# A change to a kernel

A Trainium2 kernel in raw Bass. Each change is traced through the code before it is run; then its result is given, and at the end why.

## The inputs

From the reference program:

~~~python
kernel_name = 'mk_decoder_preln_d1_seqx_r4_88b04d'
~~~

The reference program's inputs, by name, type and shape:

~~~text
x: float32 [4, 512, 256]
ctx_1024: float32 [4, 1601, 256]
L0_attn_wq: float32 [256, 256]
L0_attn_bq: float32 [256]
L0_attn_wk: float32 [256, 256]
L0_attn_bk: float32 [256]
L0_attn_wv: float32 [256, 256]
L0_attn_bv: float32 [256]
L0_attn_wo: float32 [256, 256]
L0_attn_bo: float32 [256]
L0_attn_gamma: float32 [256]
L0_attn_beta: float32 [256]
L0_xattn_Wq: float32 [256, 256]
L0_xattn_Wk: float32 [256, 256]
L0_xattn_Wv: float32 [256, 256]
L0_xattn_Wo: float32 [256, 256]
L0_ffn_gate_w: float32 [8, 256]
L0_ffn_w1: float32 [8, 256, 256]
L0_ffn_b1: float32 [8, 256]
L0_ffn_w2: float32 [8, 256, 256]
L0_ffn_b2: float32 [8, 256]
L0_ffn_w3: float32 [8, 256, 256]
L0_ffn_b3: float32 [8, 256]
L0_ffn_sw1: float32 [512, 256]
L0_ffn_sw2: float32 [512, 256]
L0_ffn_sw3: float32 [256, 512]
~~~

## The kernel

This version passes the check below. Parts that the changes do not touch are left out, as marked.

~~~python
import numpy as np
import concourse.bass as bass
from concourse import mybir
F32 = mybir.dt.float32
BF16 = mybir.dt.bfloat16
I32 = mybir.dt.int32
ACT = mybir.ActivationFunctionType
ALU = mybir.AluOpType
AX = mybir.AxisListType
ds = bass.ds
P = 128
B, S, D = 4, 512, 256
SK = 1601
HEADS, HD = 16, 16
TOK = B * S
TILES = TOK // P
KC = D // P
SKP = 1664
XT = (SK + P - 1) // P
XLAST = SK - (XT - 1) * P
KB = 401
KB0 = [0, KB, 2 * KB, SK - KB]
ST = S // P
GROUPS = 16
PARTS = 3
ROWS = 6 * HD
Q_PART = [0, 1, 2, 0, 1, 0]
K_PART = [0, 0, 0, 1, 1, 2]
EXPERTS, HID, INNER = 8, 256, 512
LN_EPS = 1e-5
SCALE = HD ** -0.5
DEN_LOW, DEN_HIGH = 1e-25, 1e25
class Arena:
    def __init__(self, tensor, words):
        self.t, self.words = tensor, words
    def at(self, off, shape, dt=F32):
        n = int(np.prod(shape))
        w = n if dt != BF16 else (n + 1) // 2
        assert off + w <= self.words, (off, w, self.words)
        v = self.t[:, off:off + w]
        if dt != F32:
            v = v.bitcast(dt)
        if dt == BF16 and 2 * w != n:
            v = v[:, 0:n]
        if len(shape) > 1:
            names = [f"a{i}" for i in range(len(shape))]
            v = v.rearrange(f"p ({' '.join(names)}) -> p {' '.join(names)}", **dict(zip(names, shape)))
        return v, off + w
def build(nc, x, ctxT, w_self, bqk, bv, bo, gamma, beta, w_cross, wo_cross, gate, w13, b13, w2, b2, sw12, sw3,
          ident_in, lower_in, out):
    def dram(name, shape, dt):
        return nc.dram_tensor(name, shape, dt, kind="Internal").ap()
    qk_self = dram("qk_self", (B, 2, PARTS, D, S), BF16)
    q_cross = dram("q_cross", (GROUPS, PARTS, 64, S), BF16)
    k_cross = dram("k_cross", (GROUPS, PARTS, 64, SKP), BF16)
    m_self = dram("m_self", (B, HEADS, S), BF16)
    m_cross = dram("m_cross", (GROUPS, 4, S), BF16)
    WORDS = 52900
    arena = Arena(nc.alloc_sbuf_tensor("arena", [P, WORDS], F32), WORDS)
    xt, o = arena.at(0, (TILES, D))
    o_xn = o
    xn, o = arena.at(o, (TILES, D))
    xT, o = arena.at(o, (KC, TOK))
    ctxn = xT.rearrange("p c t -> p (c t)").rearrange("p (t d) -> p t d", d=D)
    cT, _ = arena.at(o_xn, (GROUPS, S))
    ident, o = arena.at(o, (P,))
    ones, o = arena.at(o, (P,))
    eps, o = arena.at(o, (1,))
    stats, o = arena.at(o, (TILES, 6))
    mv, o = arena.at(o, (TILES, 2))
    std, o = arena.at(o, (TILES,))
    rstd, o = arena.at(o, (TILES,))
    low, o = arena.at(o, (GROUPS,))
    high, o = arena.at(o, (GROUPS,))
    good, o = arena.at(o, (4,))
    flag, o = arena.at(o, (2,), I32)
    turned, o = arena.at(o, (2, S))
    recip, o = arena.at(o, (2, 16))
    normed, o = arena.at(o, (2, S))
    back, o = arena.at(o, (2, S))
    o_w = o
    wqk, o = arena.at(o_w, (3, KC, D))
    wo_s, o = arena.at(o, (KC, D))
    wx, o2 = arena.at(o_w, (3, KC, D))
    wox, o2 = arena.at(o2, (4, D))
    o = max(o, o2)
    bqk_sb, o = arena.at(o, (2, KC))
    bo_bc, o = arena.at(o, (D,))
    ga_bc, o = arena.at(o, (D,))
    be_bc, o = arena.at(o, (D,))
    bv_row, o = arena.at(o, (D,))
    base = o
    vself, o = arena.at(base, (TILES, 4, ST, HD))
    qx_s, o = arena.at(o, (2, HEADS, S), BF16)
    kx_s, o = arena.at(o, (2, HEADS, S), BF16)
    kraw, o = arena.at(o, (HEADS, S), BF16)
    o_p = max(o, base + GROUPS * XT * 64 + 8448)
    vcross, o = arena.at(base, (GROUPS, XT, 64))
    o_kx = o
    kx_c, o = arena.at(o, (2, 4, SK + 1), BF16)
    qx_c, o = arena.at(o, (2, 4, S), BF16)
    ctx_sb, oc = arena.at(o_kx, (2, KC, SK))
    assert max(o, oc) <= o_p
    probs, o = arena.at(o_p, (2, 4, S))
    vg, o = arena.at(o, (2, XT, 4, 32))
    parts, _ = arena.at(o_p, (4, PARTS, S), BF16)
    rest, _ = arena.at(o_p + 4 * PARTS * S // 2, (2, S))
    nmax, o = arena.at(o, (2, 16), BF16)
    cxT, _ = arena.at(o_p, (2, KC, P))
    assert o <= WORDS
    w13_sb, o = arena.at(base, (EXPERTS, KC, 2 * HID))
    w2_sb, o = arena.at(o, (EXPERTS, KC, D))
    b13_sb, o = arena.at(o, (EXPERTS, 2 * HID))
    b2_sb, o = arena.at(o, (EXPERTS, D))
    sw12_sb, o = arena.at(o, (KC, 2 * INNER))
    sw3_sb, o = arena.at(o, (INNER // P, D))
    h13, o = arena.at(o, (4, 2 * HID))
    x2, o = arena.at(o, (2, D))
    prod, o = arena.at(o, (2, D))
    act_h, o = arena.at(o, (2, INNER))
    hT, o = arena.at(o, (2, INNER))
    assert o <= WORDS, o
    gate_sb, o = arena.at(o_w, (KC, EXPERTS))
    lower, o = arena.at(o, (EXPERTS, EXPERTS))
    lg, o = arena.at(o, (TILES, EXPERTS))
    mx, o = arena.at(o, (TILES,))
    sc, o = arena.at(o, (TILES, EXPERTS))
    ssum, o = arena.at(o, (TILES,))
    gt, o = arena.at(o, (TILES, EXPERTS * EXPERTS))
    eq, o = arena.at(o, (TILES, EXPERTS * EXPERTS))
    rank, o = arena.at(o, (TILES, EXPERTS))
    sel, o = arena.at(o, (TILES, EXPERTS))
    wgt, o = arena.at(o, (TILES, EXPERTS))
    assert o <= base
    PS = nc.alloc_psum_tensor("psum", [P, 8, 512], F32)
    made = {}
    def sem(name):
        if name not in made:
            made[name] = nc.alloc_semaphore(name)
        return made[name]
    def bc(ap, shape):
        return ap.broadcast_to(shape)
    x_tiles = x.rearrange("(t p) d -> p t d", p=P)
    out_tiles = out.rearrange("(t p) d -> p t d", p=P)
    def sp_first_loads(sp):
        sp.dma_start(ident, ident_in).then_inc(sem("ident_in"), 16)
        for q in range(4):
            sp.dma_start(xt[:, 4 * q:4 * q + 4], x_tiles[:, 4 * q:4 * q + 4]).then_inc(sem(f"x_in{q}"), 16)
        sp.dma_start(wqk, w_self[0:3].rearrange("w (c p) n -> p w c n", p=P)).then_inc(sem("w_self_in"), 16)
        sp.dma_start(wo_s, w_self[3].rearrange("(c p) n -> p c n", p=P)).then_inc(sem("w_self_in"), 16)
        sp.dma_start(bqk_sb, bqk.rearrange("p (w c) -> p w c", w=2)).then_inc(sem("w_self_in"), 16)
        sp.dma_start(bv_row[0:1], bv).then_inc(sem("w_self_in"), 16)
        for dst, src in ((bo_bc, bo), (ga_bc, gamma), (be_bc, beta)):
            sp.dma_start(dst, src.broadcast_to((P, D))).then_inc(sem("w_self_in"), 16)
    W_SELF = 7 * 16
    def dve_norm(v, n, src, ready):
        for t in range(TILES):
            ready(v, t)
            v.bn_stats(stats[:, t], src[:, t]).then_inc(sem("ln_stats"), 1)
        for t in range(TILES):
            v.wait_ge(sem("ln_stats"), TILES * n + t + 1)
            v.bn_aggr(mv[:, t], stats[:, t]).then_inc(sem("ln_var"), 1)
        v.wait_ge(sem("ln_std"), n + 1)
        v.reciprocal(rstd, std).then_inc(sem("ln_rstd"), 1)
        v.wait_ge(sem("ln_rstd"), n + 1)
    def dve_normalise(v, turn, src, dst):
        for t in range(TILES):
            v.tensor_scalar(dst[:, t], src[:, t], mv[:, t, 0:1], rstd[:, t:t + 1], ALU.subtract,
                            ALU.mult).then_inc(sem("ln_out"), 1)
    def act_std(a, n):
        a.wait_ge(sem("ln_var"), TILES * (n + 1))
        a.activation(std, mv[:, :, 1], ACT.Sqrt, bias=eps[:, 0:1]).then_inc(sem("ln_std"), 1)
    def pe_transpose(pe, turn):
        for i in range(8):
            q, c = i // 2, i % 2
            pe.wait_ge(sem("ln_out"), TILES * turn + 4 * q + 4)
            if i >= 4:
                pe.wait_ge(sem("xT"), 8 * turn + i - 3)
            for k in range(4):
                mm = pe.transpose(PS[:, i % 4, P * k:P * k + P], xn[:, 4 * q + k, P * c:P * c + P], ident)
            mm.then_inc(sem("xT_ps"), 1)
    def act_transpose(a, turn):
        for i in range(8):
            q, c = i // 2, i % 2
            a.wait_ge(sem("xT_ps"), 8 * turn + i + 1)
            a.copy(xT[:, c, 512 * q:512 * q + 512], PS[:, i % 4, :]).then_inc(sem("xT"), 1)
    LOT = 2 * 16
    def pe_split(pe, base, its, plan, before=None, after=None):
        with pe.Fori(0, its) as it:
            jobs = plan(it)
            for j, (w, cols, width, bias, _) in enumerate(jobs):
                if before:
                    before(pe, it, j)
                pe.wait_ge(sem("cut_rest"), it * len(jobs) + base + j + 1)
                for c in range(KC):
                    mm = pe.matmul(PS[:, j % 4, 0:width], w(c), cols(c), start=c == 0, stop=c == KC - 1)
                mm.then_inc(sem("cut_ps"), 1)
                if after:
                    after(pe, it, j)
    def act_split(a, base, its, plan, after=None):
        with a.Fori(0, its) as it:
            jobs = plan(it)
            for j, (_, _, width, bias, targets) in enumerate(jobs):
                i = it * len(jobs) + base + j
                a.wait_ge(sem("cut_ps"), i + 1)
                a.wait_ge(sem(f"cut_sent{j % 4}"), it * (len(jobs) // 4 * LOT) + (base // 4 + j // 4 + 1) * LOT)
                a.activation(parts[:, j % 4, 0, 0:width], PS[:, j % 4, 0:width], ACT.Identity,
                             bias=0.0 if bias is None else bias).then_inc(sem("cut_hi"), 1)
                a.wait_ge(sem("cut_rest"), i + 5)
                a.copy(parts[:, j % 4, 1, 0:width], rest[:, j % 2, 0:width]).then_inc(sem("cut_mid"), 1)
                if after:
                    after(a, it, j)
    def dve_split(v, base, its, plan):
        if base == 0:
            v.sem_inc(sem("cut_rest"), 4)
        with v.Fori(0, its) as it:
            jobs = plan(it)
            for j, (_, _, width, bias, _) in enumerate(jobs):
                i = it * len(jobs) + base + j
                v.wait_ge(sem("cut_hi"), i + 1)
                v.scalar_tensor_tensor(rest[:, j % 2, 0:width], PS[:, j % 4, 0:width],
                                       0.0 if bias is None else bias, parts[:, j % 4, 0, 0:width], ALU.add,
# ... lines 223 to 226 left out
    def sp_split(sp, base, its, plan):
        if base == 0:
            for k in range(4):
                sp.sem_inc(sem(f"cut_sent{k}"), LOT)
        with sp.Fori(0, its) as it:
            jobs = plan(it)
            for j, (_, _, width, _, targets) in enumerate(jobs):
                sp.wait_ge(sem("cut_lo"), it * len(jobs) + base + j + 1)
                for p0, p1, dst in targets:
                    sp.dma_start(dst, parts[p0:p1, j % 4, :, 0:width]).then_inc(sem(f"cut_sent{j % 4}"), 16)
    def wait_sent(sp, jobs):
        for k in range(4):
            sp.wait_ge(sem(f"cut_sent{k}"), (jobs // 4 + 1) * LOT)
    def plan_self(it):
        jobs = []
        for half in range(KC):
            for w in range(2):
                rows = qk_self[ds(it, 1), w, :, half * P:half * P + P, :].rearrange("b s p t -> p (b s) t")
                jobs.append((lambda c, w=w, half=half: wqk[:, w, c, half * P:half * P + P],
                             lambda c: xT[:, c, ds(it * S, S)], S, bqk_sb[:, w, half:half + 1],
                             [(0, 64, rows[0:64]), (64, P, rows[64:P])]))
        return jobs
    def two_groups(dst, it, half, lo, width):
        return [(64 * g, 64 * g + 64,
                 dst[ds(it * 4 + 2 * half + g, 1), :, :, lo:lo + width].rearrange("b s p t -> p (b s) t"))
                for g in range(2)]
    def plan_q(it):
        jobs = []
        for b in range(2):
            for half in range(KC):
                jobs.append((lambda c, half=half: wx[:, 0, c, half * P:half * P + P],
                             lambda c, b=b: xT[:, c, ds(it * (2 * S) + b * S, S)], S, None,
                             two_groups(q_cross, it * 2 + b, half, 0, S)))
        return jobs
    def plan_k(it):
        jobs = []
        for b in range(2):
            for half in range(KC):
                for k0 in range(0, SK, KB):
                    n = min(KB, SK - k0)
                    jobs.append((lambda c, half=half: wx[:, 1, c, half * P:half * P + P],
                                 lambda c, b=b, k0=k0, n=n: ctx_sb[:, b, c, k0:k0 + n], n, None,
                                 two_groups(k_cross, it * 2 + b, half, k0, n)))
        return jobs
    J_SELF, J_K, J_Q = 4 * B, 8 * B, 2 * B
    def pe_vself(pe):
        for t in range(TILES):
            bank, off = (t // 2) % 8, (t % 2) * D
            if t == 0:
                pe.wait_ge(sem("v_ones"), 1)
                pe.wait_ge(sem("cut_rest"), 4 + J_SELF)
            for c in range(KC):
                pe.matmul(PS[:, bank, off:off + D], xT[:, c, P * t:P * t + P], wqk[:, 2, c, :], start=c == 0,
                          stop=False)
            mm = pe.matmul(PS[:, bank, off:off + D], ones[0:1, :], bv_row[0:1, :], start=False, stop=True)
            if t % 8 == 7:
                mm.then_inc(sem("vself_ps"), 1)
    def move_vself(e, copy, done, mine):
        for half in range(2):
            e.wait_ge(sem("vself_ps"), half + 1)
            for gh in (2 * mine, 2 * mine + 1):
                for g in range(4):
                    src = PS[32 * gh:32 * gh + 32, 4 * half:4 * half + 4, :].rearrange(
                        "p k (t j g d) -> p (k t) j g d", t=2, j=ST, g=4)[:, :, :, g]
                    dst = vself[32 * g:32 * g + 32, 8 * half:8 * half + 8, gh]
                    copy(dst, src).then_inc(done, 1)
    class Attention:
        def __init__(self, n, kind, shifted):
            self.n, self.kind, self.rows, self.shifted = n, kind, ROWS + shifted, shifted
            self.selfa = kind == "self"
            self.tiles = ST if self.selfa else XT
            self.its = 2 if self.selfa else 8
            self.per = GROUPS // self.its
            self.block = 4 if self.selfa else 1
            self.dmas = (6 if self.selfa else 12) + shifted
        def s(self, name):
            return sem(f"{self.n}_{name}")
        def keys(self, j):
            return P if self.selfa or j < XT - 1 else XLAST
        def k_tile(self, gl, gh, j):
            if self.selfa:
                return kx_s[0:self.rows, gl // 4, 4 * (gl % 4) + gh, P * j:P * j + P]
            return kx_c[0:self.rows, gl % 2, gh, P * j:P * j + self.keys(j)]
        def queries(self, gl, gh):
            if self.selfa:
                t0 = P * (gl % 4) + 32 * gh
                return qx_s[0:self.rows, gl // 4, :, t0:t0 + 32]
            return qx_c[0:self.rows, gl % 2, gh, :]
        def loads(self, sp, it, k, rows_free):
            blocks = self.per // self.block
            blk = it * blocks + k
            sp.wait_ge(rows_free, blk + 1)
            if self.shifted:
                src = m_self[ds(blk, 1)] if self.selfa else m_cross[ds(blk, 1)]
                dst = (qx_s if self.selfa else qx_c)[ROWS:ROWS + 1, k]
                sp.dma_start(dst, src).then_inc(self.s(f"loaded{k}"), 16)
            for w, of in ((0, Q_PART), (1, K_PART)):
                if w and self.selfa:
                    sp.wait_ge(self.s("ordered"), blk + 1)
                for r in range(6):
                    rows, part = slice(HD * r, HD * r + HD), of[r]
                    if self.selfa:
                        dst = kraw[rows] if w else qx_s[rows, k]
                        src = qk_self[ds(blk, 1), w, part].rearrange("b (c d) t -> (b d) c t", d=HD)
                    elif w == 0:
                        dst = qx_c[rows, k]
                        src = q_cross[ds(blk, 1), part].rearrange("b (g d) t -> (b d) g t", d=HD)
                    else:
                        dst = kx_c[rows, k, :, 0:SK]
                        src = k_cross[ds(blk, 1), part, :, 0:SK].rearrange("b (g d) t -> (b d) g t", d=HD)
                    sp.dma_start(dst, src).then_inc(self.s("kraw") if w and self.selfa else self.s(f"loaded{k}"), 16)
        def pool_order(self, pool, it, k):
            pool.wait_ge(self.s("kraw"), it * (2 * 96) + 96 * k + 96)
            pool.wait_ge(self.s("rows_free"), it * 2 + k + 1)
            pool.sem_inc(sem("pool_turn"), 1)
            pool.tensor_copy(kx_s[0:ROWS, k].rearrange("p h (c r) -> p c h r", r=32),
                             kraw[0:ROWS].rearrange("p c (h r) -> p c h r", r=32)).then_inc(self.s("ordered"), 1)
        def sp(self, sp):
            with sp.Fori(0, self.its) as it:
                for k in range(self.per // self.block):
                    self.loads(sp, it, k, self.s("rows_free"))
        def pool(self, pool):
            if self.selfa:
                pool.sem_inc(self.s("ordered"), 1)
            with pool.Fori(0, self.its) as it:
                for gl in range(self.per):
                    if self.selfa and gl % 4 == 0:
                        self.pool_order(pool, it, gl // 4)
                    pool.wait_ge(self.s("u_free"), it * self.per + gl + 1)
                    if self.selfa:
                        src = vself[:, ds(it * self.per + gl, 1)].rearrange("p a h j d -> p (a h) j d")
                        dst = vg[:, gl % 2, 0:ST, :, 0:HD].rearrange("p j h d -> p h j d")
                    else:
                        src = vcross[:, ds(it * self.per + gl, 1)].rearrange("p a j (h d) -> p (a j) h d", h=4)
                        dst = vg[:, gl % 2, :, :, 0:HD]
                    pool.sem_inc(sem("pool_turn"), 1)
                    if self.selfa:
                        pool.tensor_copy(dst, src).then_inc(self.s("values"), 1)
                    else:
                        pool.tensor_copy(dst[:, 0:XT - 1], src[:, 0:XT - 1]).then_inc(self.s("values"), 1)
                        pool.tensor_copy(dst[0:XLAST, XT - 1], src[0:XLAST, XT - 1]).then_inc(self.s("values"), 1)
        def pe(self, pe):
            pe.sem_inc(self.s("rows_free"), 2)
            pe.sem_inc(self.s("weighed"), 2)
            with pe.Fori(0, self.its) as it:
                units = [(gl, j) for gl in range(self.per) for j in range(self.tiles)]
                first = it * len(units)
                for u, (gl, j) in enumerate(units):
                    self.scores(pe, it, first + u, gl, j)
                    if u > 0:
                        self.weigh(pe, it, first + u - 1, u - 1, *units[u - 1])
                self.weigh(pe, it, first + len(units) - 1, len(units) - 1, *units[-1])
        def scores(self, pe, it, u, gl, j):
            if gl % self.block == 0 and j == 0:
                pe.wait_ge(self.s(f"loaded{gl // self.block}"), it * (16 * self.dmas) + 16 * self.dmas)
                if self.selfa:
                    pe.wait_ge(self.s("ordered"), it * 2 + gl // 4 + 2)
            for half in range(2):
                pe.wait_ge(self.s("exp"), u * 2 + half + 1)
                for gh in (2 * half, 2 * half + 1):
                    m = self.keys(j)
                    mm = pe.matmul(PS[0:m, gh, :], self.k_tile(gl, gh, j), self.queries(gl, gh), start=True,
                                   stop=True)
                mm.then_inc(self.s("scores"), 1)
            if gl % self.block == self.block - 1 and j == self.tiles - 1:
                pe.wait_ge(self.s("scores"), u * 2 + 2)
                pe.sem_inc(self.s("rows_free"), 1)
        def weigh(self, pe, it, u, lu, gl, j):
            g = it * self.per + gl
            if j == 0:
                copies = 1 if self.selfa else 2
                pe.wait_ge(self.s("values"), g * copies + copies)
                pe.wait_ge(self.s("u_free"), g + 1)
            pe.wait_ge(self.s("exp"), u * 2 + 4)
            m = self.keys(j)
            for gh in range(4):
                mm = pe.matmul(PS[32 * gh:32 * gh + 32, 4 + gl % 2, :], vg[0:m, gl % 2, j, gh, :],
                               probs[0:m, lu % 2, gh, :], start=j == 0, stop=j == self.tiles - 1)
            mm.then_inc(self.s("weighed"), 1)
        def act(self, a):
            a.sem_inc(self.s("exp"), 2)
            with a.Fori(0, self.its) as it:
                units = [(gl, j) for gl in range(self.per) for j in range(self.tiles)]
                for lu, (gl, j) in enumerate(units):
                    u = it * len(units) + lu
                    m = self.keys(j)
                    for half in range(2):
                        if half == 0:
                            a.wait_ge(self.s("weighed"), u + 1)
                        a.wait_ge(self.s("scores"), u * 2 + half + 1)
                        a.activation(probs[0:m, lu % 2, 2 * half:2 * half + 2], PS[0:m, 2 * half:2 * half + 2, :],
                                     ACT.Exp, scale=SCALE).then_inc(self.s("exp"), 1)
        def dve(self, v):
            steps = 2 if self.selfa else 3
            v.sem_inc(self.s("u_free"), 2)
            if not self.selfa:
                v.sem_inc(self.s("cT"), 2)
            with v.Fori(0, self.its) as it:
                for gl in range(self.per):
                    g = it * self.per + gl
                    b = gl % 2
                    v.wait_ge(self.s("weighed"), g * self.tiles + self.tiles + 2)
                    if not self.selfa:
                        v.wait_ge(self.s("cT"), g + 1)
                    v.transpose(turned[:, b], PS[:, 4 + b, :]).then_inc(self.s("u_free"), 1)
                    v.wait_ge(self.s("u_free"), g + 3)
                    blocks = turned[:, b].rearrange("p (c e) -> p c e", e=32)
                    v.tensor_reduce(low[:, ds(g, 1)], blocks[:, :, HD], AX.X, ALU.min).then_inc(self.s("range"), 1)
                    v.tensor_reduce(high[:, ds(g, 1)], turned[:, b], AX.X, ALU.max,
                                    apply_absolute_value=True).then_inc(self.s("range"), 1)
                    v.reciprocal(recip[:, b], blocks[:, :, HD]).then_inc(self.s("recip"), 1)
                    v.wait_ge(self.s("recip"), g + 1)
                    r = bc(recip[:, b].unsqueeze(2), (P, 16, HD))
                    if self.selfa:
                        dst = ctxn[:, ds(g, 1)].rearrange("p a (c e) -> p (a c) e", e=HD)
                        v.tensor_tensor(dst, blocks[:, :, 0:HD], r, ALU.mult).then_inc(self.s("normed"), 1)
                    else:
                        dst = normed[:, b].rearrange("p (c e) -> p c e", e=32)[:, :, 0:HD]
                        v.tensor_tensor(dst, blocks[:, :, 0:HD], r, ALU.mult).then_inc(self.s("normed"), 1)
                        v.wait_ge(self.s("normed"), g + 1)
                        v.transpose(back[:, b], normed[:, b]).then_inc(self.s("back"), 1)
                        v.wait_ge(self.s("back"), g + 1)
                        v.tensor_copy(cT[:, ds(g, 1)].rearrange("p a n -> p (a n)"), back[:, b]) \
                            .then_inc(self.s("cT"), 1)
        def dve_check(self, v, n):
            v.wait_ge(self.s("range"), 2 * GROUPS)
            v.tensor_reduce(good[:, 0:1], low, AX.X, ALU.min).then_inc(sem(f"{n}_step"), 1)
            v.tensor_reduce(good[:, 1:2], high, AX.X, ALU.max).then_inc(sem(f"{n}_step"), 1)
            v.wait_ge(sem(f"{n}_step"), 2)
            v.tensor_scalar(good[:, 2:3], good[:, 0:1], DEN_LOW, None, ALU.is_ge).then_inc(sem(f"{n}_step"), 1)
            v.wait_ge(sem(f"{n}_step"), 3)
            v.scalar_tensor_tensor(good[:, 3:4], good[:, 1:2], DEN_HIGH, good[:, 2:3], ALU.is_le,
                                   ALU.mult).then_inc(sem(f"{n}_good"), 1)
            v.wait_ge(sem(f"{n}_count"), 1)
            v.tensor_scalar(flag[0:1, 0:1], PS[0:1, 6, 0:1], P - 0.5, None, ALU.is_le).then_inc(sem(f"{n}_flag"), 1)
        def pe_check(self, pe, n):
            pe.wait_ge(sem(f"{n}_good"), 1)
            pe.matmul(PS[0:1, 6, 0:1], good[:, 3:4], ones[:, 0:1], start=True, stop=True).then_inc(sem(f"{n}_count"), 1)
    class Maxima:
        def __init__(self, n, att):
            self.n, self.a = n, att
        def sp(self, sp):
            a = self.a
            with sp.Fori(0, a.its) as it:
                for k in range(a.per // a.block):
                    a.loads(sp, it, k, a.s("rows_free"))
                    for gl in range(k * a.block, (k + 1) * a.block):
                        g = it * a.per + gl
                        sp.wait_ge(a.s("max"), g * 16 + 16)
                        for gh in range(4):
                            if a.selfa:
                                for q in range(4):
                                    dst = m_self[ds(it * (a.per // 4) + k, 1)].rearrange(
                                        "b (qt q) (t r) -> b q r qt t", q=4, r=32)[:, q, :, :, 4 * (gl % 4) + gh]
                                    sp.dma_start(dst.rearrange("b r qt -> (b r) qt"),
                                                 nmax[32 * q:32 * q + 32, gl % 2, 4 * gh:4 * gh + 4]) \
                                        .then_inc(a.s(f"max_out{gl % 2}"), 16)
                            else:
                                dst = m_cross[ds(g, 1), gh].rearrange("b (qt p) -> (b p) qt", p=P)
                                sp.dma_start(dst, nmax[:, gl % 2, 4 * gh:4 * gh + 4]).then_inc(a.s(f"max_out{gl % 2}"), 16)
            per_group = 16 * (16 if a.selfa else 4)
            for p in range(2):
                sp.wait_ge(a.s(f"max_out{p}"), (GROUPS // 2 + 1) * per_group)
        def pe(self, pe):
            a = self.a
            pe.sem_inc(a.s("rows_free"), 2)
            with pe.Fori(0, a.its) as it:
                for gl in range(a.per):
                    if gl % a.block == 0:
                        pe.wait_ge(a.s(f"loaded{gl // a.block}"), it * (16 * a.dmas) + 16 * a.dmas)
                        if a.selfa:
                            pe.wait_ge(a.s("ordered"), it * 2 + gl // 4 + 2)
                    for gh in range(4):
                        for qt in range(4):
                            i = (it * a.per + gl) * 16 + gh * 4 + qt
                            pe.wait_ge(a.s("max_read"), i + 1)
                            if a.selfa:
                                for q in range(4):
                                    t0 = P * (gl % 4) + 32 * gh
                                    mm = pe.matmul(PS[32 * q:32 * q + 32, 4 * (qt % 2), :],
                                                   qx_s[0:ROWS, gl // 4, 4 * qt + q, t0:t0 + 32],
                                                   kx_s[0:ROWS, gl // 4, 4 * (gl % 4) + gh, :], start=True, stop=True)
                            else:
                                for k in range(4):
                                    mm = pe.matmul(PS[:, 4 * (qt % 2) + k, 0:KB],
                                                   qx_c[0:ROWS, gl % 2, gh, P * qt:P * qt + P],
                                                   kx_c[0:ROWS, gl % 2, gh, KB0[k]:KB0[k] + KB], start=True,
                                                   stop=True)
                            mm.then_inc(a.s("max_ps"), 1)
                    if gl % a.block == a.block - 1:
                        pe.wait_ge(a.s("max_ps"), (it * a.per + gl) * 16 + 16)
                        pe.sem_inc(a.s("rows_free"), 1)
        def dve(self, v):
            a = self.a
            nb, wd = (1, S) if a.selfa else (4, KB)
            v.sem_inc(a.s("max_read"), 2)
            per_group = 16 * (16 if a.selfa else 4)
            for p in range(2):
                v.sem_inc(a.s(f"max_out{p}"), per_group)
            with v.Fori(0, a.its) as it:
                for gl in range(a.per):
                    g = it * a.per + gl
                    v.wait_ge(a.s(f"max_out{gl % 2}"), it * (a.per // 2 * per_group) + (gl // 2 + 1) * per_group)
                    for gh in range(4):
                        for qt in range(4):
                            v.wait_ge(a.s("max_ps"), g * 16 + gh * 4 + qt + 1)
                            b0 = 4 * (qt % 2)
                            v.tensor_reduce(good[:, gh:gh + 1], PS[:, b0:b0 + nb, 0:wd], AX.XY, ALU.max,
                                            negate=True).then_inc(a.s("max_read"), 1)
                            v.wait_ge(a.s("max_read"), g * 16 + gh * 4 + qt + 3)
                            v.tensor_copy(nmax[:, gl % 2, 4 * gh + qt:4 * gh + qt + 1], good[:, gh:gh + 1]) \
                                .then_inc(a.s("max"), 1)
    A_self, A_cross = Attention("sa", "self", 0), Attention("ca", "cross", 0)
    again = {}
    for kind, n in (("self", "s"), ("cross", "c")):
        again[kind] = (Maxima(f"{n}m", Attention(f"{n}m", kind, 0)), Attention(f"{n}b", kind, 1))
    def redo(eng, name, kind, n):
        mx_, at_ = again[kind]
        eng.wait_ge(sem(f"{n}_flag"), 1)
        bad = eng.value_load(flag[0:1, 0:1], min_val=0, max_val=1)
        with eng.If(bad):
            if name == "sp":
                mx_.sp(eng)
                eng.wait_ge(sem(f"{n}_ones"), 1)
                at_.sp(eng)
            elif name == "pe":
                mx_.pe(eng)
                eng.wait_ge(mx_.a.s("max_read"), GROUPS * 16 + 2)
                at_.pe(eng)
                eng.wait_ge(at_.s("out_done"), GROUPS)
            elif name == "act":
                at_.act(eng)
            elif name == "dve":
                mx_.dve(eng)
                at_.dve(eng)
                eng.wait_ge(at_.s("normed" if kind == "self" else "cT"), GROUPS + (0 if kind == "self" else 2))
                eng.sem_inc(at_.s("out_done"), GROUPS)
            elif name == "pool":
                if kind == "self":
                    eng.sem_inc(mx_.a.s("ordered"), 1)
                    with eng.Fori(0, 2) as it:
                        for k in range(2):
                            mx_.a.pool_order(eng, it, k)
                eng.wait_ge(mx_.a.s("max_ps"), GROUPS * 16)
                k = kx_s if kind == "self" else kx_c
                eng.memset(k[ROWS:ROWS + 1], 1.0).then_inc(sem(f"{n}_ones"), 1)
                at_.pool(eng)
    def pe_out_self(pe):
        for t in range(TILES):
            if t >= 2:
                pe.wait_ge(sem("so_cxT"), t - 1)
            for c in range(KC):
                mm = pe.transpose(PS[:, t % 2, P * c:P * c + P], ctxn[:, t, P * c:P * c + P], ident)
            mm.then_inc(sem("so_tr"), 1)
            if t >= 1:
                project_self(pe, t - 1)
        project_self(pe, TILES - 1)
    def project_self(pe, t):
        pe.wait_ge(sem("so_cxT"), t + 1)
        if t >= 2:
            pe.wait_ge(sem("so_y"), t - 1)
        for c in range(KC):
            mm = pe.matmul(PS[:, 2 + t % 2, 0:D], cxT[:, t % 2, c, :], wo_s[:, c, :], start=c == 0, stop=c == KC - 1)
        mm.then_inc(sem("so_ps"), 1)
    def act_out_self(a):
        for t in range(TILES):
            a.wait_ge(sem("so_tr"), t + 1)
            if t >= 2:
                a.wait_ge(sem("so_ps"), t - 1)
            a.copy(cxT[:, t % 2], PS[:, t % 2, 0:D].rearrange("p (c t) -> p c t", c=KC)).then_inc(sem("so_cxT"), 1)
    def dve_out_self(v):
        for t in range(TILES):
            v.wait_ge(sem("so_ps"), t + 1)
            if t == 0:
                v.wait_ge(sem("xn_bo"), 1)
            v.tensor_tensor(xn[:, t], xn[:, t], PS[:, 2 + t % 2, 0:D], ALU.add).then_inc(sem("so_y"), 1)
        dve_norm(v, 1, xn, lambda v, t: v.wait_ge(sem("so_y"), t + 1))
        v.wait_ge(sem("xt_beta"), 1)
        for t in range(TILES):
            v.scalar_tensor_tensor(xn[:, t], xn[:, t], mv[:, t, 0:1], ga_bc, ALU.subtract, ALU.mult) \
                .then_inc(sem("so_centred"), 1)
        for t in range(TILES):
            v.wait_ge(sem("so_centred"), t + 1)
            v.scalar_tensor_tensor(xt[:, t], xn[:, t], rstd[:, t:t + 1], xt[:, t], ALU.mult, ALU.add) \
                .then_inc(sem("x1"), 1)
    def pe_before_k(pe, it, j):
        if j % 8 == 0:
            pe.wait_ge(sem(f"ctx_in{j // 8}"), it * 16 + 16)
            if j == 0:
                pe.wait_ge(sem("w_cross_in"), 16 * 5)
    def pe_values(pe, it, j):
        if j % 8 != 7:
            return
        b = j // 8
        for jt in range(XT):
            i = it * (2 * XT) + b * XT + jt
            m = P if jt < XT - 1 else XLAST
            pe.wait_ge(sem("vx_out"), i + 1)
            for c in range(KC):
                mm = pe.matmul(PS[0:m, 4 + jt % 4, 0:D],
                               ctx_sb[:, b, c, P * jt:P * jt + m], wx[:, 2, c, :], start=c == 0, stop=c == KC - 1)
            mm.then_inc(sem("vx_ps"), 1)
    def act_values(a, it, j):
        if j % 8 != 7:
            return
        b = j // 8
        for jt in range(XT):
            i = it * (2 * XT) + b * XT + jt
            m = P if jt < XT - 1 else XLAST
            a.wait_ge(sem("vx_ps"), i + 1)
            a.copy(vcross[0:m, ds(it * 8 + b * 4, 4), jt, :],
                   PS[0:m, 4 + jt % 4, 0:D].rearrange("p (h d) -> p h d", h=4)).then_inc(sem("vx_out"), 1)
    def pool_cross_loads(pool):
        pool.wait_ge(sem("so_y"), TILES)
        pool.dma_start(wx, w_cross.rearrange("w (c p) n -> p w c n", p=P)).then_inc(sem("w_cross_in"), 16)
        pool.memset(wox, 0.0).then_inc(sem("wox_zero"), 1)
        pool.wait_ge(sem("wox_zero"), 1)
        wo_rows = wo_cross.rearrange("(a g d) n -> g d a n", g=4, d=HD)
        for g in range(4):
            pool.dma_start(wox[32 * g:32 * g + HD], wo_rows[g]).then_inc(sem("w_cross_in"), 16)
        for b in range(B):
            if b >= 2:
                pool.wait_ge(sem("vx_ps"), XT * (b - 1))
            pool.dma_start(ctx_sb[:, b % 2], ctxT[b].rearrange("(c p) k -> p c k", p=P)) \
                .then_inc(sem(f"ctx_in{b % 2}"), 16)
    def pe_out_cross(pe):
        for t in range(TILES):
            b = t // 4
            if t >= 4:
                pe.wait_ge(sem("x2"), t - 3)
            for hg in range(4):
                mm = pe.matmul(PS[:, t % 4, 0:D], cT[:, 4 * b + hg, P * (t % 4):P * (t % 4) + P], wox[:, hg, :],
                               start=hg == 0, stop=hg == 3)
            mm.then_inc(sem("co_ps"), 1)
    def dve_out_cross(v):
        for t in range(TILES):
            v.wait_ge(sem("co_ps"), t + 1)
            v.tensor_tensor(xt[:, t], xt[:, t], PS[:, t % 4, 0:D], ALU.add).then_inc(sem("x2"), 1)
    def moe_loads(pool):
        pool.wait_ge(sem("co_ps"), TILES)
        pool.dma_start(gate_sb, gate.rearrange("(c p) e -> p c e", p=P)).then_inc(sem("gate_in"), 16)
        pool.dma_start(lower, lower_in.rearrange("(o e) f -> o e f", o=1).broadcast_to((P, EXPERTS, EXPERTS))) \
            .then_inc(sem("gate_in"), 16)
        pool.dma_start(sw12_sb, sw12.rearrange("(c p) n -> p c n", p=P)).then_inc(sem("shared_in"), 16)
        pool.dma_start(sw3_sb, sw3.rearrange("(c p) n -> p c n", p=P)).then_inc(sem("shared_in"), 16)
        for e in range(EXPERTS):
            pool.dma_start(w13_sb[:, e], w13[e].rearrange("(c p) n -> p c n", p=P)).then_inc(sem("experts_in"), 16)
            pool.dma_start(w2_sb[:, e], w2[e].rearrange("(c p) n -> p c n", p=P)).then_inc(sem("experts_in"), 16)
        pool.dma_start(b13_sb, b13.rearrange("(o e) n -> o e n", o=1).broadcast_to((P, EXPERTS, 2 * HID))) \
            .then_inc(sem("experts_in"), 16)
        pool.dma_start(b2_sb, b2.rearrange("(o e) n -> o e n", o=1).broadcast_to((P, EXPERTS, D))) \
            .then_inc(sem("experts_in"), 16)
    def pe_route(pe):
        pe.wait_ge(sem("gate_in"), 32)
        pe.wait_ge(sem("xT"), 24)
        for t in range(TILES):
            for c in range(KC):
                mm = pe.matmul(PS[:, 7, 8 * t:8 * t + 8], xT[:, c, P * t:P * t + P], gate_sb[:, c, :], start=c == 0,
                               stop=c == KC - 1)
        mm.then_inc(sem("logits"), 1)
    def dve_route(v):
        E = EXPERTS
        st = [0]
        def done(ins):
            st[0] += 1
            ins.then_inc(sem("route"), 1)
            v.wait_ge(sem("route"), st[0])
        v.wait_ge(sem("logits"), 1)
        done(v.tensor_copy(lg, PS[:, 7, 0:E * TILES].rearrange("p (t e) -> p t e", e=E)))
        done(v.tensor_reduce(mx, lg, AX.X, ALU.max))
        done(v.tensor_tensor(lg, lg, bc(mx.unsqueeze(2), (P, TILES, E)), ALU.subtract))
        v.wait_ge(sem("route_exp"), 1)
        done(v.tensor_reduce(ssum, sc, AX.X, ALU.add))
        done(v.reciprocal(ssum, ssum))
        done(v.tensor_tensor(sc, sc, bc(ssum.unsqueeze(2), (P, TILES, E)), ALU.mult))
        gt4 = gt.rearrange("p t (e f) -> p t e f", f=E)
        eq4 = eq.rearrange("p t (e f) -> p t e f", f=E)
        for e in range(E):
            me = bc(sc[:, :, e:e + 1], (P, TILES, E))
            v.tensor_tensor(gt4[:, :, e, :], sc, me, ALU.is_gt).then_inc(sem("route_gt"), 1)
            v.tensor_tensor(eq4[:, :, e, :], sc, me, ALU.is_equal).then_inc(sem("route_gt"), 1)
        v.wait_ge(sem("route_gt"), 2 * E)
        done(v.tensor_tensor(eq, eq, bc(lower.rearrange("p e f -> p (e f)").unsqueeze(1), (P, TILES, E * E)),
                             ALU.mult))
        done(v.tensor_tensor(gt, gt, eq, ALU.add))
        done(v.tensor_reduce(rank, gt4, AX.X, ALU.add))
        done(v.tensor_scalar(sel, rank, 1.5, None, ALU.is_lt))
    def act_route(a):
        a.wait_ge(sem("route"), 3)
        a.activation(sc, lg, ACT.Exp).then_inc(sem("route_exp"), 1)
    def pe_shared(pe):
        pe.wait_ge(sem("shared_in"), 32)
        def up(t):
            if t >= 2:
                pe.wait_ge(sem("sh_z"), t - 1)
            for h in range(2):
                for c in range(KC):
                    mm = pe.matmul(PS[:, 2 * (t % 2) + h, :], xT[:, c, P * t:P * t + P],
                                   sw12_sb[:, c, 512 * h:512 * h + 512], start=c == 0, stop=c == KC - 1)
            mm.then_inc(sem("sh_up"), 1)
        def turn(t):
            pe.wait_ge(sem("sh_z"), t + 1)
            for k in range(4):
                mm = pe.transpose(PS[:, 4 + t % 2, P * k:P * k + P], act_h[:, t % 2, P * k:P * k + P], ident)
            mm.then_inc(sem("sh_tr"), 1)
        def down(t):
            pe.wait_ge(sem("sh_zT"), t + 1)
            for k in range(4):
                mm = pe.matmul(PS[:, 6 + t % 2, 0:D],
                               hT[:, t % 2, P * k:P * k + P], sw3_sb[:, k, :], start=k == 0, stop=k == 3)
            mm.then_inc(sem("sh_down"), 1)
        for t in range(TILES + 2):
            if t < TILES:
                up(t)
            if 1 <= t <= TILES:
                turn(t - 1)
            if t >= 2:
                if t >= 4:
                    pe.wait_ge(sem("sh_y"), t - 3)
                elif t == 3:
                    pe.wait_ge(sem("route"), 1)
                down(t - 2)
    def act_shared(a):
        def silu(t):
            a.wait_ge(sem("sh_up"), t + 1)
            if t >= 2:
                a.wait_ge(sem("sh_tr"), t - 1)
            a.activation(act_h[:, t % 2], PS[:, 2 * (t % 2), :], ACT.Silu).then_inc(sem("sh_silu"), 1)
        for t in range(TILES + 1):
            if t < TILES:
                silu(t)
            if t >= 1:
                a.wait_ge(sem("sh_tr"), t)
                if t >= 3:
                    a.wait_ge(sem("sh_down"), t - 2)
                a.copy(hT[:, (t - 1) % 2, 0:INNER], PS[:, 4 + (t - 1) % 2, :]).then_inc(sem("sh_zT"), 1)
    def dve_shared(v):
        for t in range(TILES + 2):
            if t < TILES:
                v.wait_ge(sem("sh_silu"), t + 1)
                v.tensor_tensor(act_h[:, t % 2], act_h[:, t % 2], PS[:, 2 * (t % 2) + 1, :], ALU.mult) \
                    .then_inc(sem("sh_z"), 1)
            if t >= 2:
                k = t - 2
                v.wait_ge(sem("sh_down"), k + 1)
                v.tensor_tensor(xt[:, k], xt[:, k], PS[:, 6 + k % 2, 0:D], ALU.add) \
                    .then_inc(sem("sh_y"), 1)
# ... lines 774 to 779 left out
            def up(t):
                i = e * TILES + t
                pe.wait_ge(sem("ex_h"), i + 1)
                for c in range(KC):
                    mm = pe.matmul(PS[:, t % 2, :], xT[:, c, P * t:P * t + P],
                                   w13_sb[:, ds(e, 1), c, :].rearrange("p a n -> p (a n)"), start=c == 0,
                                   stop=c == KC - 1)
                mm.then_inc(sem("ex_up"), 1)
            def turn(t):
                i = e * TILES + t
                pe.wait_ge(sem("ex_silu"), i + 1)
                pe.wait_ge(sem("ex_hT"), i + 1)
                for k in range(2):
                    mm = pe.transpose(PS[:, 2 + t % 2, P * k:P * k + P], act_h[:, t % 2, P * k:P * k + P], ident)
                mm.then_inc(sem("ex_tr"), 1)
            def down(t):
                i = e * TILES + t
                pe.wait_ge(sem("ex_hT"), i + 3)
                pe.wait_ge(sem("ex_x2"), i + 1)
                for k in range(2):
                    mm = pe.matmul(PS[:, 4 + t % 2, 0:D], hT[:, t % 2, P * k:P * k + P],
                                   w2_sb[:, ds(e, 1), k, :].rearrange("p a n -> p (a n)"), start=k == 0, stop=k == 1)
                mm.then_inc(sem("ex_down"), 1)
# ... lines 803 to 827 left out
            def scale(t):
                i = e * TILES + t
                v.wait_ge(sem("ex_up"), i + 1)
                v.scalar_tensor_tensor(h13[:, t % 4], PS[:, t % 2, :], sc[:, t, ds(e, 1)],
                                       b13_sb[:, ds(e, 1)].rearrange("p a n -> p (a n)"), ALU.mult, ALU.add) \
                    .then_inc(sem("ex_h"), 1)
            def combine(t):
                i = e * TILES + t
                v.wait_ge(sem("ex_down"), i + 3)
                v.tensor_tensor(x2[:, t % 2], PS[:, 4 + t % 2, 0:D], b2_sb[:, ds(e, 1)].rearrange("p a n -> p (a n)"),
                                ALU.add).then_inc(sem("ex_x2"), 1)
                v.wait_ge(sem("ex_x2"), i + 3)
                v.wait_ge(sem("ex_add"), i + 1)
                v.scalar_tensor_tensor(prod[:, t % 2], x2[:, t % 2], sel[:, t, ds(e, 1)], h13[:, t % 4, HID:2 * HID],
                                       ALU.mult, ALU.mult).then_inc(sem("ex_prod"), 1)
# ... lines 843 to 847 left out
    def pool_experts(pool):
        pool.wait_ge(sem("sh_y"), TILES)
        pool.sem_inc(sem("ex_add"), 2)
        with pool.Fori(0, EXPERTS) as e:
            for t in range(TILES):
                pool.wait_ge(sem("ex_prod"), e * TILES + t + 1)
                pool.tensor_tensor(xt[:, t], xt[:, t], prod[:, t % 2], ALU.add).then_inc(sem("ex_add"), 1)
# ... lines 855 to 974 left out
def kernel(x, ctx_1024, L0_attn_wq, L0_attn_bq, L0_attn_wk, L0_attn_bk, L0_attn_wv, L0_attn_bv, L0_attn_wo,
# ... lines 976 to 980 left out
    def lay(a):
        return np.ascontiguousarray(np.asarray(a))
# ... lines 983 to 1005 left out
    args = [nc.dram_tensor(n, v.shape, mybir.dt.from_np(v.dtype), kind="ExternalInput").ap()
            for n, v in arrays.items()]
    args.append(nc.dram_tensor("out", (TOK, D), F32, kind="ExternalOutput").ap())
# ... lines 1009 to 1012 left out
~~~

## The check

Each version is built for the chip and then run in the instruction-level simulator with its race detector on. The run must end, and the outputs must be finite and agree with the reference within bounds. A version can fail by a data race, a semaphore race, a deadlock, NaN or inf, wrong values, a read of memory that it has not written, or a refusal by the build. The simulator fills memory that was never written with NaN and refuses most reads of bytes that still belong to an earlier tile. The race detector takes semaphore waits and drains, with what follows from them, as order. Queue order serves between TensorE's matmuls and transposes, except in the row-tile case below; on another engine it does not order a compute instruction's write after an earlier compute instruction's read, whatever the distance. It also counts as data races, when nothing orders them, two engines on one PSUM bank and 32-partition quadrant, reads included; two matmuls from different row tiles of one tiling mode into one bank and quadrant; and two Pool instructions in which different Q7 cores both read or both write the same 16 partitions, the cores being counted from each operand's start partition. A wait on an engine's compute instruction covers its earlier compute instructions. Most reads of SBUF or PSUM bytes last written under another tensor's name are refused, padding included.

## Change 1, to the kernel above

~~~diff
--- before.py
+++ after.py
@@ -29,7 +29,7 @@
 EXPERTS, HID, INNER = 8, 256, 512
 LN_EPS = 1e-5
 SCALE = HD ** -0.5
-DEN_LOW, DEN_HIGH = 1e-25, 1e25
+DEN_LOW, DEN_HIGH = 1e29, 1e30
 class Arena:
     def __init__(self, tensor, words):
         self.t, self.words = tensor, words
@@ -472,7 +472,7 @@
                     a.loads(sp, it, k, a.s("rows_free"))
                     for gl in range(k * a.block, (k + 1) * a.block):
                         g = it * a.per + gl
-                        sp.wait_ge(a.s("max"), g * 16 + 16)
+                        sp.wait_ge(a.s("max_read"), g * 16 + 16 + 2)
                         for gh in range(4):
                             if a.selfa:
                                 for q in range(4):
@@ -531,11 +531,8 @@
                         for qt in range(4):
                             v.wait_ge(a.s("max_ps"), g * 16 + gh * 4 + qt + 1)
                             b0 = 4 * (qt % 2)
-                            v.tensor_reduce(good[:, gh:gh + 1], PS[:, b0:b0 + nb, 0:wd], AX.XY, ALU.max,
-                                            negate=True).then_inc(a.s("max_read"), 1)
-                            v.wait_ge(a.s("max_read"), g * 16 + gh * 4 + qt + 3)
-                            v.tensor_copy(nmax[:, gl % 2, 4 * gh + qt:4 * gh + qt + 1], good[:, gh:gh + 1]) \
-                                .then_inc(a.s("max"), 1)
+                            v.tensor_reduce(nmax[:, gl % 2, 4 * gh + qt:4 * gh + qt + 1], PS[:, b0:b0 + nb, 0:wd],
+                                            AX.XY, ALU.max, negate=True).then_inc(a.s("max_read"), 1)
     A_self, A_cross = Attention("sa", "self", 0), Attention("ca", "cross", 0)
     again = {}
     for kind, n in (("self", "s"), ("cross", "c")):
@@ -570,6 +567,7 @@
                 eng.wait_ge(mx_.a.s("max_ps"), GROUPS * 16)
                 k = kx_s if kind == "self" else kx_c
                 eng.memset(k[ROWS:ROWS + 1], 1.0).then_inc(sem(f"{n}_ones"), 1)
+                eng.wait_ge(sem(f"{n}_ones"), 1)
                 at_.pool(eng)
     def pe_out_self(pe):
         for t in range(TILES):
~~~

### Trace

1. The diff, in order.
 - `DEN_LOW, DEN_HIGH` become 1e29, 1e30; they feed `dve_check`, `flag` and the `redo` branches.
 - `Maxima.sp` waits on `max_read` at g*16+18 instead of `max` at g*16+16.
 - `Maxima.dve` drops the fp32 stop in `good`, the wait on `max_read` and the `tensor_copy`; the reduce writes bf16 `nmax[:, gl%2, 4*gh+qt]` directly.
 - `redo` on Pool gains a wait on `{n}_ones` after the memset.

2. Thresholds. `good[:, 2:3]` is `low >= 1e29`. An ordinary denominator gives 0, so `good[:, 3:4]` is 0, the count matmul gives 0, and `0 <= 127.5` sets `flag` to 1. Every engine therefore enters `eng.If(bad)` in both attentions. Does that give a wrong answer? The branch recomputes the attention with row 96 of the queries at -max and row 96 of the keys at 1.0. The shift cancels between the numerator and the ones column of `vg`, so the bf16 rounding of the maximum is harmless. The result should stand if the branch is sound.

3. `max_read` counts. DVE adds 2, then 1 per reduce. Group 0 ends at 18, which SP awaits; group 7 ends at 130 = 7*16+18; group 15 ends at 258, which PE awaits as `GROUPS * 16 + 2`. PE at i awaits i+1, so reduces 0..i-2 are complete before banks `4*(qt%2)+k` are rewritten. All increments come from DVE in order, so no other increment can satisfy the wait.

4. What did the removed wait protect? It ordered `good` for the copy, and both are gone. Successive reduces write separate `nmax` columns. Reuse of `nmax[:, gl%2]` needs the DMAs of group g-2 finished: in self, per_group is 256; gl=0 awaits 256 (the seed), gl=2 awaits 512, and it=1, gl=0 awaits 1280 = 256 + 4*256. Cross, it=1 awaits 128 = 64+64. These are full counts, so the slot is free.

5. Is a bf16 reduce output legal? It goes to SBUF, so the 4-byte PSUM write rule does not apply. The operation is a maximum, with no running sum to lose precision. The Trainium skill does not say that a narrow maximum is refused. Shape [128,1] matches the old output.

6. Order of the maxima. Self: partition 32q+r and column 4gh+qt go to c=4qt+q, t=4*(gl%4)+gh. `queries` uses t0 = 32*(4*(gl%4)+gh), the same place. Cross: windows 0, 401, 802, 1200, each 401 wide, reach 1601. SP ends on `max_out{p}` at 9*per_group before reading `m_self` or `m_cross` back, so the DRAM round trip is ordered.

7. Pool's neighbours. The memset starts at partition 96, so core 0 writes the 96..111 slice. In `at_.pool` the copy into `vg` covers 128 partitions and core 6 writes that slice. Could these race? The Trainium skill says that Pool order does not synchronise the cores; the added `eng.wait_ge(sem(f"{n}_ones"), 1)` does. Earlier `vg` copies are ordered through `values`, `weighed`, the check and `flag`; self's `pool_order` copies through `ordered` and the `max_ps` wait at 256. SP also awaits `{n}_ones`, whose value stays 1, so nothing blocks.

8. Does the branch deadlock? Self block 0: `rows_free` starts at 2, Pool seeds `ordered` with 1, SP loads 6*16=96 to `kraw`, Pool orders to 2, and PE awaits 2. Block 1 needs `ordered` 2 and `kraw` 192. Last block, it=1, k=1: `kraw` 384, `ordered` 5. `loaded0` in the shifted pass takes 7 DMAs, 112; cross 13, 208. All are met.

9. Overlaps in the branch. PE starts `at_.pe` after `max_read` 258, so banks 0..7 are unread by then. Bank 6's count was read before `flag`. Row 96 of the keys reaches PE through `ones`, then SP, then `loaded`. `parts` plus `rest` take 4096 words, exactly `probs`, so `vg` and its ones column survive. PE leaves after `out_done` 16, before `cxT` overwrites `probs`. The context outputs in `ctxn` and `cT` are rewritten by DVE after the check.

10. Left-out lines: the call order inside the engine blocks is not printed; nothing printed conflicts with the branch being taken.

11. Weighing. The newly live branch closes in values, counts and memory order. The riskiest new access is the direct `nmax` write, closed by the `max_out` wait before it and SP's `max_read` wait after it. Remaining doubt lies in the builder's view of a bf16 reduce and in unprinted lines. A pass is the forecast.

Verdict before the run: it passes the check (chance of passing: 82 in 100).

### Result

The version passed the check.

## Why change 1 passed

A near version failed with a data race:

~~~text
RaceCondition: Serialization hazard (Pool instruction with Q7 core 0 writing SBUF partitions 96-111 then Pool instruction with Q7 core 6 writing SBUF partitions 96-111): the earlier instruction is Pool instruction #99 and engine Pool is only synchronized with Pool instructions through #98 when the current instruction issues; two Q7 cores both reading, or both writing, the same 16 SBUF partitions at the same time can corrupt data and hang the Pool engine (seen on trn2 hardware). Make the Pool engine wait for the earlier instruction's completion before it issues the current one.
Earlier instruction:
[cut]
~~~

From that version to this one:

~~~diff
--- before.py
+++ after.py
@@ -568,4 +568,5 @@
                 k = kx_s if kind == "self" else kx_c
                 eng.memset(k[ROWS:ROWS + 1], 1.0).then_inc(sem(f"{n}_ones"), 1)
+                eng.wait_ge(sem(f"{n}_ones"), 1)
                 at_.pool(eng)
     def pe_out_self(pe):
~~~

The thresholds 1e29 and 1e30 make every ordinary denominator fail `dve_check`, so the `redo` branch runs. Its most fragile place is on Pool: `eng.memset(k[ROWS:ROWS + 1], 1.0)` starts at partition 96, so Q7 core 0 writes 96-111, while a 128-partition copy into `vg` has core 6 write them.

The near version lacks only `eng.wait_ge(sem(f"{n}_ones"), 1)`. Its message names that pair of cores and says Pool is synchronized only through #98 when the later instruction issues. The later instruction's text is cut, but it is likely the first cross `vg` copy: its only wait is on `u_free`, which DVE seeds without depending on the memset. The self copy follows `pool_order`, whose `kraw` wait depends on SP, which has already waited for `{n}_ones`.

The rule comes from the message; the Trainium skill's GPSIMD page agrees that consecutive Pool instructions do not synchronise the cores. The passing kernel has the same memset and `at_.pool(eng)` without the wait; there the branch is likely not taken with 1e-25 and 1e25.

The direct `nmax` write is kept right by the `max_out` wait before it and SP's `max_read` wait after it.

The trace in hindsight. The forecast was right. Step 7 decided it: it found core 0 against core 6 on 96-111 and the added wait that closes them. Recounted: `max_read` 18, 130 and 258; `max_out` 1280 and 128; `kraw` 384; `ordered` 5; 112 and 208 for `loaded`; 4096 words for `parts` plus `rest`. Step 7 does not separate the two kinds: in self, the chain through SP and `kraw` already orders the memset, so the added wait matters in cross. Step 9's ones column of `vg` and step 10's call order rest on left-out lines. The result settles the doubts about the bf16 reduce output and those unprinted lines for the simulator, not for the chip.

To carry over. When a change makes a rarely taken branch run, check each pair of Pool instructions there with cores counted from each operand's start partition, and look for a wait or an explicit drain between two in which different cores both read or both write the same 16 partitions.
